# A change to a kernel

A Trainium2 kernel in raw Bass. Each change is traced through the code before it is run; then its result is given, and at the end why.

## The inputs

The reference program's inputs, by name, type and shape:

~~~text
x: float32 [16, 128, 128]
fside_Bx1x1024x16_0: float32 [16, 1, 128, 16]
cond_1024: float32 [16, 128]
L0_cond_W: float32 [128, 128]
L0_cond_fc_bias: float32 [128]
L0_ffn_W1: float32 [512, 128]
L0_ffn_b1: float32 [512]
L0_ffn_W2: float32 [128, 512]
L0_ffn_b2: float32 [128]
L1_cond_Wxz: float32 [128, 128]
L1_cond_bxz: float32 [128]
L1_cond_Whz: float32 [128, 128]
L1_cond_bhz: float32 [128]
L1_cond_Wxr: float32 [128, 128]
L1_cond_bxr: float32 [128]
L1_cond_Whr: float32 [128, 128]
L1_cond_bhr: float32 [128]
L1_cond_Wxh: float32 [128, 128]
L1_cond_bxh: float32 [128]
L1_cond_Whh: float32 [128, 128]
L1_cond_bhh: float32 [128]
L1_cond_Whq: float32 [128, 128]
L1_cond_bhq: float32 [128]
L1_ffn_router_w: float32 [32, 128]
L1_ffn_router_b: float32 [32]
L1_ffn_weights1: float32 [32, 128, 32]
L1_ffn_bias1: float32 [32, 32]
L1_ffn_weights2: float32 [32, 32, 128]
L1_ffn_bias2: float32 [32, 128]
~~~

## The kernel

This version passes the check below. Lines that stand in the diff are not repeated here, as marked.

~~~python
from contextlib import ExitStack
import numpy as np
import concourse.bass as bass
from concourse import mybir
F32 = mybir.dt.float32
BF16 = mybir.dt.bfloat16
F16 = mybir.dt.float16
U32 = mybir.dt.uint32
ALU = mybir.AluOpType
ACT = mybir.ActivationFunctionType
AX = mybir.AxisListType
B, T, C = 16, 128, 128
R = 16
FF = 4 * C
NF = FF // C
E, HE = 32, 32
NE = E * HE // 128
STEPS = 16
K = T // STEPS
N = STEPS * B
EPS = 1e-5
LOW_RANK_SCALE = 1.0 / (C * R)
OFF = 1e30
V_FC, V_COND, V_B1, V_B2, V_BHQ, V_E1 = 0, 1, 1 + B, 1 + B + NF, 2 + B + NF, 3 + B + NF
NV = V_E1 + NE
WXR, WXZ, WXH, WHR, WHZ, WHH, WHQ = range(7)
GATES = 3
def cols(k, n=N):
    return slice(k * n, (k + 1) * n) if isinstance(k, int) else bass.ds(k * n, n)
def build(nc, xT, vT, early, vectors, ffn, gru, gate_bias, consts, expand, router,
          w1, w2, bias2, outT):
    ctx = ExitStack()
    with ctx:
        def sb(name, shape, dt=F32):
            return ctx.enter_context(nc.sbuf_tensor(name, shape, dt))
        def bank(name):
            return ctx.enter_context(nc.psum_tensor(name, [128, 512], F32))
        def sem(name):
            return ctx.enter_context(nc.semaphore(name))
        x_sb = sb("x_sb", [128, B, T])
        v_sb = sb("v_sb", [R, B, C])
        wt_sb = sb("wt_sb", [128, C])
        vec = sb("vec", [128, NV])
        ffn_sb = sb("ffn_sb", [128, 2, FF])
        gru_sb = sb("gru_sb", [128, 7, C])
        gb_sb = sb("gb_sb", [3, 2, GATES, C])
        const_sb = sb("const_sb", [128, 128 + 96 + 3])
        expand_sb = sb("expand_sb", [E, NE * 128])
        router_sb = sb("router_sb", [128, 2, E])
        w1_sb = sb("w1_sb", [128, NE * 128])
        w2_sb = sb("w2_sb", [128, NE, C])
        b2_sb = sb("b2_sb", [96, C])
        weff = sb("weff", [128, B, C])
# ... lines 54 to 74 stand in the diff
        b2part = sb("b2part", [96, 3, C], BF16)
# ... lines 76 to 84 stand in the diff
        pen = sb("pen", [128, 2, 96], BF16)
        penT = sb("penT", [E, N], BF16)
        maskT = sb("maskT", [96, N], BF16)
        res = sb("res", [128, 2, N])
        r_sb = sb("r_sb", [128, 2, B])
        z_sb = sb("z_sb", [128, 2, B])
        cand = sb("cand", [128, 2, B])
        keep = sb("keep", [128, 2, B])
        rh = sb("rh", [128, 2, B])
        zh = sb("zh", [128, 2, B])
        m = sb("m", [128, 2, B])
        rh_p = sb("rh_p", [128, 2, 2, B], F16)
        zh_p = sb("zh_p", [128, 2, 2, B], F16)
        m_p = sb("m_p", [128, 2, 2, B], F16)
        R_bank = [bank("R0"), bank("R1")]
        ZH_bank = [bank("ZH0"), bank("ZH1")]
        F_bank = [bank("F0"), bank("F1")]
        O_bank = bank("O")
        L_bank = bank("L")
        maskT_ps = L_bank[:, 320:320 + N // 2].bitcast(BF16)
        x_in = [sem(f"x_in{i}") for i in range(4)]
        v_in, early_in, vec_in, ffn_in, gru_in = (sem(n) for n in
            ("v_in", "early_in", "vec_in", "ffn_in", "gru_in"))
        gb_in, const_in, expand_in, router_in, w1_in, w2_in, b2_in = (sem(n) for n in
            ("gb_in", "const_in", "expand_in", "router_in", "w1_in", "w2_in", "b2_in"))
        ones_set = sem("ones_set")
        vv_mm, weff_made, pre_mm, pre_made, g_made = (sem(n) for n in
            ("vv_mm", "weff_made", "pre_mm", "pre_made", "g_made"))
        bias_made, asum_made, gamma_mm, thr_step, below_made, wq_made = (sem(n) for n in
            ("bias_made", "asum_made", "gamma_mm", "thr_step", "below_made", "wq_made"))
        gb_step, b2_step, ident_made, expand_made = (sem(n) for n in
            ("gb_step", "b2_step", "ident_made", "expand_made"))
        ffn_hid_mm, ffn_relu, ffn_out_mm, x1_made = (sem(n) for n in
            ("ffn_hid_mm", "ffn_relu", "ffn_out_mm", "x1_made"))
        proj_mm = sem("proj_mm")
        whq_mm, y2_made, logit_mm, logits_made, top_made, idx_made, pen_made = (sem(n) for n in
            ("whq_mm", "y2_made", "logit_mm", "logits_made", "top_made", "idx_made", "pen_made"))
        turn_mm, masks_made, exp_hid_mm, exp_relu, exp_out_mm, res_made, out_sent = (sem(n) for n in
            ("turn_mm", "masks_made", "exp_hid_mm", "exp_relu", "exp_out_mm", "res_made", "out_sent"))
        r_mm, z_mm, cand_mm = sem("r_mm"), sem("z_mm"), sem("cand_mm")
        r_made, z_made, cand_made = sem("r_made"), sem("z_made"), sem("cand_made")
        keep_made, h_made = sem("keep_made"), sem("h_made")
# ... lines 127 to 133 stand in the diff
                par, t = 1 - par, STEPS - 1
            return hist[:, par, t * B:(t + 1) * B]
        @block.sync
        def _(sp):
            sp.dma_start(v_sb[:], vT).then_inc(v_in, 16)
            for i in range(4):
                sp.dma_start(x_sb[:, 4 * i:4 * i + 4, :], xT[:, 4 * i:4 * i + 4, :]).then_inc(x_in[i], 16)
            sp.dma_start(gb_sb[:], gate_bias).then_inc(gb_in, 16)
            sp.dma_start(const_sb[:], consts).then_inc(const_in, 16)
            sp.dma_start(router_sb[:], router).then_inc(router_in, 16)
            sp.dma_start(w2_sb[:], w2).then_inc(w2_in, 16)
            sp.dma_start(b2_sb[:], bias2).then_inc(b2_in, 16)
            def store(f, par):
                sp.wait_ge(res_made, f + 1)
                sp.dma_start(outT[:, cols(f)], res[:, par, :]).then_inc(out_sent, 16)
                sp.wait_ge(out_sent, 16 * f + 16)
            for f in range(K):
                store(f, f % 2)
        @block.gpsimd
# ... lines 153 to 158 stand in the diff
            act.dma_start(vec[:], vectors).then_inc(vec_in, 16)
            act.dma_start(ffn_sb[:], ffn).then_inc(ffn_in, 16)
            act.dma_start(gru_sb[:], gru).then_inc(gru_in, 16)
            act.dma_start(expand_sb[:], expand).then_inc(expand_in, 16)
# ... lines 163 to 169 stand in the diff
                nc.scalar.activation(y_sb[:], L_bank[:, 0:N], ACT.Identity,
# ... lines 171 to 177 stand in the diff
                nc.scalar.activation(g[:].rearrange("p (t b) -> p b t", b=B)[:, 4 * i:4 * i + 4, :],
                                     pre[:, i % 2, :, :], ACT.Gelu).then_inc(g_made, 1)
            for j in range(NF):
                ffn_hidden_relu(0, j)
            def gru_chunk(k, par, experts, ffn):
                for t in range(STEPS):
                    p = t % 2
                    act.wait_ge(r_mm, k * STEPS + t + 1)
                    nc.scalar.activation(r_sb[:, p, :], R_bank[par][:, t * B:(t + 1) * B],
                                         ACT.Sigmoid).then_inc(r_made, 1)
                    act.wait_ge(z_mm, k * STEPS + t + 1)
                    nc.scalar.activation(z_sb[:, p, :], ZH_bank[par][:, t * B:(t + 1) * B],
                                         ACT.Sigmoid).then_inc(z_made, 1)
                    if experts and t == 1:
                        y_evacuate(k - 1)
                    act.wait_ge(cand_mm, k * STEPS + t + 1)
                    nc.scalar.activation(cand[:, p, :], ZH_bank[par][:, N + t * B:N + (t + 1) * B],
                                         ACT.Tanh).then_inc(cand_made, 1)
                    if ffn and t < NF:
                        ffn_hidden_relu(k + 1, t)
                    if experts and 7 <= t < 7 + NE:
                        expert_relu(k - 1, t - 7)
            gru_chunk(0, 0, False, True)
            for k in range(1, K - 1):
                gru_chunk(k, k % 2, True, True)
            gru_chunk(K - 1, (K - 1) % 2, True, False)
            y_evacuate(K - 1)
            for c in range(NE):
                expert_relu(K - 1, c)
        @block.vector
        def _(dve):
            def x1_evacuate(n):
                dve.wait_ge(ffn_out_mm, n + 1)
                nc.vector.scalar_tensor_tensor(
                    out=x1[:, cols(n)].rearrange("p (t b) -> p t b", b=B),
                    in0=O_bank[:, 0:N].rearrange("p (t b) -> p t b", b=B),
                    scalar=vec[:, V_B2:V_B2 + 1],
                    in1=x_sb[:, :, cols(n, STEPS)].rearrange("p b t -> p t b"),
                    op0=ALU.add, op1=ALU.add).then_inc(x1_made, 1)
            def logits(q):
                dve.wait_ge(logit_mm, q + 1)
                nc.vector.tensor_tensor(
                    lg[:], L_bank[:, N:N + 2 * E].rearrange("p (i e) -> p i e", i=2),
                    router_sb[:, 1:2, :].broadcast_to([128, 2, E]), ALU.add).then_inc(logits_made, 1)
            def best_logit(q):
                dve.wait_ge(logits_made, q + 1)
                for i in range(2):
                    nc.vector.max(top[:, i, :], lg[:, i, :]).then_inc(top_made, 1)
            def best_expert(q):
                dve.wait_ge(top_made, 2 * q + 2)
                for i in range(2):
                    nc.vector.max_index(idx[:, i, :], top[:, i, :], lg[:, i, :]).then_inc(idx_made, 1)
            def penalties(q):
                dve.wait_ge(idx_made, 2 * q + 2)
                for i in range(2):
                    nc.vector.tensor_scalar(pen[:, i, :], const_sb[:, 128:224], idx[:, i, 0:1], 1.0,
                                            ALU.is_equal, ALU.subtract).then_inc(pen_made, 1)
            def masks(q):
                dve.wait_ge(turn_mm, q + 1)
                nc.vector.tensor_copy(penT[:], maskT_ps[0:E, :]).then_inc(masks_made, 1)
                nc.vector.tensor_scalar(maskT[:], maskT_ps[0:96, :], 1.0, None, ALU.add).then_inc(masks_made, 1)
            def finish(f, par):
                dve.wait_ge(exp_out_mm, f * NE + NE)
                if not isinstance(f, int) or f >= 2:
                    dve.wait_ge(out_sent, f * 16 - 16)
# ... lines 243 to 248 stand in the diff
            h0 = vec[:, V_COND:V_COND + B]
            nc.vector.tensor_copy(hist[:, 1, (STEPS - 1) * B:N], h0).then_inc(h_made, 1)
            nc.vector.tensor_copy(m_p[:, 0, 0, :], h0).then_inc(m_hi, 1)
            dve.wait_ge(m_hi, 1)
            nc.vector.tensor_tensor(m_p[:, 0, 1, :], h0, m_p[:, 0, 0, :], ALU.subtract).then_inc(m_lo, 1)
            dve.wait_ge(early_in, 16)
            for i in range(4):
                dve.wait_ge(vv_mm, i + 1)
                nc.vector.scalar_tensor_tensor(
                    out=weff[:, 4 * i:4 * i + 4, :],
                    in0=[F_bank[0], F_bank[1], R_bank[0], R_bank[1]][i][:].rearrange("p (b c) -> p b c", b=4),
                    scalar=LOW_RANK_SCALE,
                    in1=wt_sb[:].rearrange("p (o c) -> p o c", o=1).broadcast_to([128, 4, C]),
                    op0=ALU.mult, op1=ALU.add).then_inc(weff_made, 1)
            dve.wait_ge(ffn_in, 16)
            nc.vector.tensor_reduce(asum[:], ffn_sb[:], AX.X, ALU.add,
                                    apply_absolute_value=True).then_inc(asum_made, 1)
            dve.wait_ge(bias_made, 1)
            for i in range(4):
                dve.wait_ge(pre_mm, i + 1)
                if i >= 2:
                    dve.wait_ge(g_made, i - 1)
                nc.vector.tensor_tensor(
                    pre[:, i % 2, :, :],
                    [ZH_bank[0], ZH_bank[1], O_bank, L_bank][i][:].rearrange("p (b t) -> p b t", b=4),
                    seq_bias[:, 4 * i:4 * i + 4].rearrange("p (b o) -> p b o", o=1).broadcast_to([128, 4, T]),
                    ALU.add).then_inc(pre_made, 1)
                if i == 0:
                    dve.wait_ge(gamma_mm, 1)
                    nc.vector.tensor_scalar(gam[:], F_bank[0][:, 0:2], 1.0 / (FF * C), EPS,
                                            ALU.mult, ALU.add).then_inc(thr_step, 1)
                    dve.wait_ge(thr_step, 1)
                    nc.vector.tensor_scalar(thr[:], gam[:], 0.5, None, ALU.mult).then_inc(thr_step, 1)
                    nc.vector.tensor_scalar(nthr[:], gam[:], -0.5, None, ALU.mult).then_inc(thr_step, 1)
                    dve.wait_ge(thr_step, 3)
                if i < 2:
                    nc.vector.tensor_scalar(below[:, i, :], ffn_sb[:, i, :], nthr[:, i:i + 1], None,
                                            ALU.is_lt).then_inc(below_made, 1)
                else:
                    dve.wait_ge(below_made, i - 1)
# ... lines 289 to 298 stand in the diff
            nc.vector.tensor_tensor(gsum[:], flat[:, 0, :], flat[:, 1, :], ALU.add).then_inc(gb_step, 1)
            dve.wait_ge(gb_step, 1)
            nc.vector.tensor_copy(gpart[:, 0, :], gsum[:]).then_inc(gb_step, 1)
            dve.wait_ge(gb_step, 2)
            nc.vector.tensor_tensor(gres[:, 0, :], gsum[:], gpart[:, 0, :], ALU.subtract).then_inc(gb_step, 1)
            dve.wait_ge(gb_step, 3)
            nc.vector.tensor_copy(gpart[:, 1, :], gres[:, 0, :]).then_inc(gb_step, 1)
            dve.wait_ge(gb_step, 4)
            nc.vector.tensor_tensor(gres[:, 1, :], gres[:, 0, :], gpart[:, 1, :], ALU.subtract).then_inc(gb_step, 1)
            dve.wait_ge(gb_step, 5)
            nc.vector.tensor_copy(gpart[:, 2, :], gres[:, 1, :]).then_inc(gb_step, 1)
            pick = const_sb[:, 224:227]
            nc.vector.tensor_scalar(gpick[:, 0, :], gpart[:, 0, :], pick[0:3, 0:1], None, ALU.mult).then_inc(gb_step, 1)
            dve.wait_ge(gb_step, 7)
            nc.vector.scalar_tensor_tensor(out=gpick[:, 1, :], in0=gpart[:, 1, :], scalar=pick[0:3, 1:2],
                                           in1=gpick[:, 0, :], op0=ALU.mult, op1=ALU.add).then_inc(gb_step, 1)
            dve.wait_ge(gb_step, 8)
# ... lines 316 to 328 stand in the diff
                    dve.wait_ge(b2_step, 1)
                    nc.vector.tensor_tensor(b2res[:, 0, :], b2_sb[:], b2part[:, 0, :], ALU.subtract).then_inc(b2_step, 1)
                if t == 8:
                    dve.wait_ge(b2_step, 2)
                    nc.vector.tensor_copy(b2part[:, 1, :], b2res[:, 0, :]).then_inc(b2_step, 1)
                if t == 9:
                    dve.wait_ge(b2_step, 3)
                    nc.vector.tensor_tensor(b2res[:, 1, :], b2res[:, 0, :], b2part[:, 1, :], ALU.subtract).then_inc(b2_step, 1)
                if t == 10:
                    dve.wait_ge(b2_step, 4)
                    nc.vector.tensor_copy(b2part[:, 2, :], b2res[:, 1, :]).then_inc(b2_step, 1)
                if t == 11:
                    dve.wait_ge(b2_step, 5)
# ... lines 342 to 348 stand in the diff
                    step = k * STEPS + t
                    dve.wait_ge(h_made, step + 1)
                    dve.wait_ge(r_made, step + 1)
                    nc.vector.tensor_tensor(rh_p[:, p, 0, :], r_sb[:, p, :], h_old, ALU.mult).then_inc(rh_hi, 1)
                    nc.vector.tensor_tensor(rh[:, p, :], r_sb[:, p, :], h_old, ALU.mult).then_inc(rh_full, 1)
                    dve.wait_ge(rh_hi, step + 1)
                    dve.wait_ge(rh_full, step + 1)
                    nc.vector.tensor_tensor(rh_p[:, p, 1, :], rh[:, p, :], rh_p[:, p, 0, :],
                                            ALU.subtract).then_inc(rh_lo, 1)
                    dve.wait_ge(z_made, step + 1)
                    nc.vector.tensor_tensor(zh_p[:, q, 0, :], z_sb[:, p, :], h_old, ALU.mult).then_inc(zh_hi, 1)
                    nc.vector.tensor_tensor(zh[:, q, :], z_sb[:, p, :], h_old, ALU.mult).then_inc(zh_full, 1)
                    nc.vector.tensor_scalar(keep[:, p, :], z_sb[:, p, :], -1.0, 1.0,
                                            ALU.mult, ALU.add).then_inc(keep_made, 1)
                    dve.wait_ge(zh_hi, step + 1)
                    dve.wait_ge(zh_full, step + 1)
                    nc.vector.tensor_tensor(zh_p[:, q, 1, :], zh[:, q, :], zh_p[:, q, 0, :],
                                            ALU.subtract).then_inc(zh_lo, 1)
                    dve.wait_ge(keep_made, step + 1)
                    dve.wait_ge(cand_made, step + 1)
                    nc.vector.tensor_tensor(m_p[:, q, 0, :], keep[:, p, :], cand[:, p, :], ALU.mult).then_inc(m_hi, 1)
                    nc.vector.tensor_tensor(m[:, q, :], keep[:, p, :], cand[:, p, :], ALU.mult).then_inc(m_full, 1)
                    dve.wait_ge(m_hi, step + 2)
                    dve.wait_ge(m_full, step + 1)
                    nc.vector.tensor_tensor(m_p[:, q, 1, :], m[:, q, :], m_p[:, q, 0, :],
                                            ALU.subtract).then_inc(m_lo, 1)
                    nc.vector.tensor_tensor(h_new, zh[:, q, :], m[:, q, :], ALU.add).then_inc(h_made, 1)
                    if first:
# ... lines 377 to 437 stand in the diff
                for i in range(2):
                    ins = nc.tensor.transpose(maskT_ps[0:96, i * 128:(i + 1) * 128], pen[:, i, :], ident[:])
                ins.then_inc(turn_mm, 1)
            def expert_hidden(q, c):
                if c == 0:
                    pe.wait_ge(masks_made, 2 * q + 2)
# ... lines 444 to 461 stand in the diff
                    ins = mm([F_bank[0], F_bank[1], R_bank[0], R_bank[1]][i][:, (b % 4) * C:(b % 4 + 1) * C],
                             v_sb[:, b, :], v_sb[:, b, :], start=True, stop=True)
                ins.then_inc(vv_mm, 1)
            for i in range(4):
                pe.wait_ge(weff_made, i + 1)
                pe.wait_ge(x_in[i], 16)
                for b in range(4 * i, 4 * i + 4):
                    ins = mm([ZH_bank[0], ZH_bank[1], O_bank, L_bank][i][:, (b % 4) * T:(b % 4 + 1) * T],
                             weff[:, b, :], x_sb[:, b, :], start=True, stop=True)
                ins.then_inc(pre_mm, 1)
                if i == 0:
# ... lines 473 to 479 stand in the diff
            ffn_hidden(0, 1)
            ffn_out(0, 0)
            ffn_hidden(0, 2)
            ffn_out(0, 1)
# ... lines 484 to 490 stand in the diff
            def gru_chunk(k, par, first, experts, ffn, fin):
                for t in range(STEPS):
                    q = t % 2
                    step = k * STEPS + t
                    at = slice(t * B, (t + 1) * B)
                    r_out, z_out = R_bank[par][:, at], ZH_bank[par][:, at]
                    if not (first and t == 0):
                        pe.wait_ge(zh_lo, step)
                        product(r_out, 0, zh_p[:, q, 0, :])
                        product(r_out, 0, zh_p[:, q, 1, :], low=True)
                    pe.wait_ge(m_hi, step + 1)
                    product(r_out, 0, m_p[:, q, 0, :])
                    if not (first and t == 0):
                        product(z_out, 1, zh_p[:, q, 0, :])
                        product(z_out, 1, zh_p[:, q, 1, :], low=True)
                    product(z_out, 1, m_p[:, q, 0, :])
                    pe.wait_ge(m_lo, step + 1)
                    product(r_out, 0, m_p[:, q, 1, :], low=True).then_inc(r_mm, 1)
# ... lines 509 to 516 stand in the diff
                        expert_hidden(k - 1, t - 7)
                    if ffn and t == 15:
                        project(k + 1, 1 - par, 2)
                    pe.wait_ge(z_made, step + 1)
                    pe.wait_ge(rh_hi, step + 1)
                    c_out = ZH_bank[par][:, N + t * B:N + (t + 1) * B]
                    product(c_out, 2, rh_p[:, q, 0, :])
                    pe.wait_ge(rh_lo, step + 1)
# ... lines 525 to 536 stand in the diff
                        project(k + 1, 1 - par, 1)
# ... lines 538 to 544 stand in the diff
                gru_chunk(k, k % 2, False, True, True, True)
            gru_chunk(K - 1, (K - 1) % 2, False, True, False, True)
            pe.wait_ge(h_made, K * STEPS + 1)
            whq(K - 1, (K - 1) % 2)
            router_logits(K - 1)
            turn_masks(K - 1)
            expert_hidden(K - 1, 0)
            expert_hidden(K - 1, 1)
            pe.wait_ge(res_made, K - 1)
            for c in range(NE):
                expert_out(K - 1, c)
                if c + 2 < NE:
                    expert_hidden(K - 1, c + 2)
def kernel(x, fside_Bx1x1024x16_0, cond_1024, L0_cond_W, L0_cond_fc_bias, L0_ffn_W1, L0_ffn_b1,
           L0_ffn_W2, L0_ffn_b2, L1_cond_Wxz, L1_cond_bxz, L1_cond_Whz, L1_cond_bhz, L1_cond_Wxr,
           L1_cond_bxr, L1_cond_Whr, L1_cond_bhr, L1_cond_Wxh, L1_cond_bxh, L1_cond_Whh, L1_cond_bhh,
           L1_cond_Whq, L1_cond_bhq, L1_ffn_router_w, L1_ffn_router_b, L1_ffn_weights1,
           L1_ffn_bias1, L1_ffn_weights2, L1_ffn_bias2):
    import concourse.bacc as bacc
    from concourse.bass_utils import run_bass_kernel_spmd
    a = np.asarray
    f32 = np.float32
    rows = [a(L0_cond_fc_bias)[None], a(cond_1024), a(L0_ffn_b1).reshape(NF, 128), a(L0_ffn_b2)[None],
            a(L1_cond_bhq)[None], a(L1_ffn_bias1).reshape(NE, 128)]
    arrays = {
        "xT": a(x).transpose(2, 0, 1),
        "vT": a(fside_Bx1x1024x16_0)[:, 0].transpose(2, 0, 1),
        "early": a(L0_cond_W).T,
        "vectors": np.concatenate(rows, 0).T,
        "ffn": np.stack([a(L0_ffn_W1).T, a(L0_ffn_W2).T.reshape(NF, 128, C).transpose(1, 0, 2).reshape(128, FF)], 1),
        "gru": np.stack([a(w).T for w in (L1_cond_Wxr, L1_cond_Wxz, L1_cond_Wxh, L1_cond_Whr,
                                          L1_cond_Whz, L1_cond_Whh, L1_cond_Whq)], 1),
        "gate_bias": np.stack([np.stack([np.stack([a(L1_cond_bxr), a(L1_cond_bxz), a(L1_cond_bxh)]),
                                         np.stack([a(L1_cond_bhr), a(L1_cond_bhz), a(L1_cond_bhh)])])] * 3),
        "consts": np.concatenate([np.eye(128, dtype=f32), np.tile(np.arange(E, dtype=f32), (128, 3)),
                                  np.eye(128, 3, dtype=f32)], 1),
        "expand": np.repeat(np.eye(E, dtype=f32), HE, axis=1),
        "router": np.stack([a(L1_ffn_router_w).T, np.stack([a(L1_ffn_router_b)] * 128)], 1),
        "w1": a(L1_ffn_weights1).transpose(1, 0, 2).reshape(C, E * HE),
        "w2": a(L1_ffn_weights2).reshape(NE, 128, C).transpose(1, 0, 2),
        "bias2": np.concatenate([a(L1_ffn_bias2)] * 3, 0),
    }
    arrays = {n: np.ascontiguousarray(v) for n, v in arrays.items()}
    nc = bacc.Bacc("TRN2", target_bir_lowering=False, num_devices=1)
    args = [nc.dram_tensor(n, v.shape, mybir.dt.from_np(v.dtype), kind="ExternalInput").ap()
            for n, v in arrays.items()]
    out = nc.dram_tensor("outT", (C, T * B), F32, kind="ExternalOutput").ap()
    build(nc, *args, out)
    r = run_bass_kernel_spmd(nc, [arrays], core_ids=[0])
    return np.ascontiguousarray(a(r.results[0]["outT"]).reshape(C, T, B).transpose(2, 1, 0))
~~~

## The check

Each version is built for the chip and then run in the instruction-level simulator with its race detector on. The run must end, and the outputs must be finite and agree with the reference within bounds. A version can fail by a data race, a semaphore race, a deadlock, NaN or inf, wrong values, a read of memory that it has not written, or a refusal by the build. The simulator fills memory that was never written with NaN and refuses most reads of bytes that still belong to an earlier tile. The race detector takes semaphore waits and drains, with what follows from them, as order. Queue order serves between TensorE's matmuls and transposes, except in the row-tile case below; on another engine it does not order a compute instruction's write after an earlier compute instruction's read, whatever the distance. It also counts as data races, when nothing orders them, two engines on one PSUM bank and 32-partition quadrant, reads included; two matmuls from different row tiles of one tiling mode into one bank and quadrant; and two Pool instructions in which different Q7 cores both read or both write the same 16 partitions, the cores being counted from each operand's start partition. A wait on an engine's compute instruction covers its earlier compute instructions. Most reads of SBUF or PSUM bytes last written under another tensor's name are refused, padding included.

## Change 1, to the kernel above

~~~diff
--- before.py
+++ after.py
@@ -54,21 +54,29 @@
         seq_bias = sb("seq_bias", [128, B])
         pre = sb("pre", [128, 2, 4, T])
         g = sb("g", [128, T * B])
+        g_hi = sb("g_hi", [128, T * B], F16)
+        g_lo = sb("g_lo", [128, T * B], F16)
         ones = sb("ones", [128, 128])
         ones3 = sb("ones3", [3, N], BF16)
         asum = sb("asum", [128, 2])
         gam = sb("gam", [128, 2])
         thr = sb("thr", [128, 2])
         nthr = sb("nthr", [128, 2])
-        below = sb("below", [128, 2, FF])
-        wq = sb("wq", [128, 2, FF])
+        below = sb("below", [128, 2, FF], F16)
+        wq = sb("wq", [128, 2, FF], F16)
         gsum = sb("gsum", [3, GATES * C])
         gres = sb("gres", [3, 2, GATES * C])
         gpart = sb("gpart", [3, 3, GATES * C], BF16)
         gpick = sb("gpick", [3, 2, GATES * C], BF16)
         gbias3 = sb("gbias3", [3, GATES * C], BF16)
-        w_hi = sb("w_hi", [128, GATES, C], F16)
-        w_lo = sb("w_lo", [128, GATES, C], F16)
+        gru_hi = sb("gru_hi", [128, WHQ, C], F16)
+        gru_lo = sb("gru_lo", [128, WHQ, C], F16)
+        w1_hi = sb("w1_hi", [128, NE * 128], F16)
+        w1_lo = sb("w1_lo", [128, NE * 128], F16)
+        w2_hi = sb("w2_hi", [128, NE, C], F16)
+        w2_lo = sb("w2_lo", [128, NE, C], F16)
+        router_hi = sb("router_hi", [128, E], F16)
+        router_lo = sb("router_lo", [128, E], F16)
         ident = sb("ident", [128, 128], BF16)
         expand_off = sb("expand_off", [E, NE * 128], BF16)
         b2res = sb("b2res", [96, 2, C])
@@ -76,9 +84,15 @@
         b2pick = sb("b2pick", [96, 2, C], BF16)
         bias2_3 = sb("bias2_3", [96, C], BF16)
         x1 = sb("x1", [128, T * B])
-        hid = sb("hid", [128, 4, N])
+        x1_hi = sb("x1_hi", [128, N], F16)
+        x1_lo = sb("x1_lo", [128, N], F16)
+        hid = sb("hid", [128, 2, N])
+        hid_hi = sb("hid_hi", [128, 4, N], F16)
+        hid_lo = sb("hid_lo", [128, 4, N], F16)
         hist = sb("hist", [128, 2, N])
         y_sb = sb("y_sb", [128, N])
+        y_hi = sb("y_hi", [128, N], F16)
+        y_lo = sb("y_lo", [128, N], F16)
         lg = sb("lg", [128, 2, E])
         top = sb("top", [128, 2, 8])
         idx = sb("idx", [128, 2, 8], U32)
@@ -127,7 +141,14 @@
         rh_full, zh_full, m_full = sem("rh_full"), sem("zh_full"), sem("m_full")
         rh_hi, zh_hi, m_hi = sem("rh_hi"), sem("zh_hi"), sem("m_hi")
         rh_lo, zh_lo, m_lo = sem("rh_lo"), sem("zh_lo"), sem("m_lo")
-        w_hi_made, w_lo_made = sem("w_hi_made"), sem("w_lo_made")
+        gru_hi_made, gru_lo_made = sem("gru_hi_made"), sem("gru_lo_made")
+        g0_lo_made = sem("g0_lo_made")
+        w1_hi_made, w2_hi_made, router_hi_made, w_lo_made = (sem(n) for n in
+            ("w1_hi_made", "w2_hi_made", "router_hi_made", "w_lo_made"))
+        g_hi_made, g_lo_made, x1_hi_made, x1_lo_made = (sem(n) for n in
+            ("g_hi_made", "g_lo_made", "x1_hi_made", "x1_lo_made"))
+        ffn_hi, ffn_lo, exp_hi, exp_lo, y_hi_made, y_lo_made = (sem(n) for n in
+            ("ffn_hi", "ffn_lo", "exp_hi", "exp_lo", "y_hi_made", "y_lo_made"))
         block = ctx.enter_context(nc.Block())
         def hist_col(par, t):
             if t < 0:
@@ -153,6 +174,55 @@
         def _(pool):
             nc.gpsimd.memset(ones[:], 1.0).then_inc(ones_set, 1)
             nc.gpsimd.memset(ones3[:], 1.0).then_inc(ones_set, 1)
+            def g_low(n):
+                pool.wait_ge(g_hi_made, n + 1)
+                nc.gpsimd.tensor_tensor(g_lo[:, cols(n)], g[:, cols(n)], g_hi[:, cols(n)],
+                                        ALU.subtract).then_inc(g_lo_made, 1)
+            def x1_low(n):
+                pool.wait_ge(x1_hi_made, n + 1)
+                nc.gpsimd.tensor_tensor(x1_lo[:], x1[:, cols(n)], x1_hi[:], ALU.subtract).then_inc(x1_lo_made, 1)
+            def ffn_low(n, j):
+                pool.wait_ge(ffn_hi, n * NF + j + 1)
+                nc.gpsimd.tensor_tensor(hid_lo[:, j, :], hid[:, j % 2, :], hid_hi[:, j, :],
+                                        ALU.subtract).then_inc(ffn_lo, 1)
+            def y_low(q):
+                pool.wait_ge(y_hi_made, q + 1)
+                nc.gpsimd.tensor_tensor(y_lo[:], y_sb[:], y_hi[:], ALU.subtract).then_inc(y_lo_made, 1)
+            def expert_low(q, c):
+                pool.wait_ge(exp_hi, q * NE + c + 1)
+                nc.gpsimd.tensor_tensor(hid_lo[:, c % 4, :], hid[:, c % 2, :], hid_hi[:, c % 4, :],
+                                        ALU.subtract).then_inc(exp_lo, 1)
+            g_low(1)
+            for j in range(NF):
+                ffn_low(0, j)
+            x1_low(0)
+            def chunk(k, first, experts, ffn, more_g):
+                if ffn:
+                    ffn_low(k + 1, 0)
+                if experts:
+                    y_low(k - 1)
+                if ffn:
+                    for j in range(1, NF):
+                        ffn_low(k + 1, j)
+                    x1_low(k + 1)
+                if more_g:
+                    g_low(k + 2)
+                if first:
+                    for hi_made, full, hi, lo in ((w1_hi_made, w1_sb[:], w1_hi[:], w1_lo[:]),
+                                                  (w2_hi_made, w2_sb[:], w2_hi[:], w2_lo[:]),
+                                                  (router_hi_made, router_sb[:, 0, :], router_hi[:], router_lo[:])):
+                        pool.wait_ge(hi_made, 1)
+                        nc.gpsimd.tensor_tensor(lo, full, hi, ALU.subtract).then_inc(w_lo_made, 1)
+                if experts:
+                    for c in range(NE):
+                        expert_low(k - 1, c)
+            chunk(0, True, False, True, True)
+            for k in range(1, K - 1):
+                chunk(k, False, True, True, k + 2 < K)
+            chunk(K - 1, False, True, False, False)
+            y_low(K - 1)
+            for c in range(NE):
+                expert_low(K - 1, c)
         @block.scalar
         def _(act):
             act.dma_start(wt_sb[:], early).then_inc(early_in, 16)
@@ -163,7 +233,9 @@
             act.dma_start(w1_sb[:], w1).then_inc(w1_in, 16)
             def ffn_hidden_relu(n, j):
                 act.wait_ge(ffn_hid_mm, n * NF + j + 1)
-                nc.scalar.activation(hid[:, j, :], F_bank[j % 2][:, 0:N], ACT.Relu,
+                if j >= 2:
+                    act.wait_ge(ffn_lo, n * NF + j - 1)
+                nc.scalar.activation(hid[:, j % 2, :], F_bank[j % 2][:, 0:N], ACT.Relu,
                                      bias=vec[:, V_B1 + j:V_B1 + j + 1]).then_inc(ffn_relu, 1)
             def y_evacuate(q):
                 act.wait_ge(whq_mm, q + 1)
@@ -171,7 +243,9 @@
                                      bias=vec[:, V_BHQ:V_BHQ + 1]).then_inc(y2_made, 1)
             def expert_relu(q, c):
                 act.wait_ge(exp_hid_mm, q * NE + c + 1)
-                nc.scalar.activation(hid[:, c % 4, :], F_bank[c % 2][:, 0:N], ACT.Relu,
+                if c >= 2:
+                    act.wait_ge(exp_lo, q * NE + c - 1)
+                nc.scalar.activation(hid[:, c % 2, :], F_bank[c % 2][:, 0:N], ACT.Relu,
                                      bias=vec[:, V_E1 + c:V_E1 + c + 1]).then_inc(exp_relu, 1)
             for i in range(4):
                 act.wait_ge(pre_made, i + 1)
@@ -243,6 +317,22 @@
                 nc.vector.scalar_tensor_tensor(out=res[:, par, :], in0=O_bank[:, 0:N], scalar=0.0,
                                                in1=x1[:, cols(f)], op0=ALU.max,
                                                op1=ALU.add).then_inc(res_made, 1)
+            def g_high(n):
+                nc.vector.tensor_copy(g_hi[:, cols(n)], g[:, cols(n)]).then_inc(g_hi_made, 1)
+            def x1_high(n):
+                dve.wait_ge(x1_made, n + 1)
+                nc.vector.tensor_copy(x1_hi[:], x1[:, cols(n)]).then_inc(x1_hi_made, 1)
+            def ffn_high(n, j):
+                dve.wait_ge(ffn_relu, n * NF + j + 1)
+                nc.vector.tensor_copy(hid_hi[:, j, :], hid[:, j % 2, :]).then_inc(ffn_hi, 1)
+            def y_high(q):
+                dve.wait_ge(y2_made, q + 1)
+                nc.vector.tensor_copy(y_hi[:], y_sb[:]).then_inc(y_hi_made, 1)
+            def expert_high(q, c):
+                dve.wait_ge(exp_relu, q * NE + c + 1)
+                if c >= 4:
+                    dve.wait_ge(exp_out_mm, q * NE + c - 3)
+                nc.vector.tensor_copy(hid_hi[:, c % 4, :], hid[:, c % 2, :]).then_inc(exp_hi, 1)
             dve.wait_ge(vec_in, 16)
             nc.vector.tensor_scalar(seq_bias[:], vec[:, V_COND:V_COND + B], vec[:, V_FC:V_FC + 1], None,
                                     ALU.add).then_inc(bias_made, 1)
@@ -289,10 +379,20 @@
                     nc.vector.scalar_tensor_tensor(out=wq[:, i - 2, :], in0=ffn_sb[:, i - 2, :],
                                                    scalar=thr[:, i - 2:i - 1], in1=below[:, i - 2, :],
                                                    op0=ALU.is_gt, op1=ALU.subtract).then_inc(wq_made, 1)
+            dve.wait_ge(g_made, 4)
+            g_high(0)
+            g_high(1)
+            dve.wait_ge(g_hi_made, 1)
+            nc.vector.tensor_tensor(g_lo[:, cols(0)], g[:, cols(0)], g_hi[:, cols(0)],
+                                    ALU.subtract).then_inc(g0_lo_made, 1)
+            ffn_high(0, 0)
             dve.wait_ge(gru_in, 16)
-            nc.vector.tensor_copy(w_hi[:], gru_sb[:, WHR:WHR + GATES, :]).then_inc(w_hi_made, 1)
-            dve.wait_ge(w_hi_made, 1)
-            nc.vector.tensor_tensor(w_lo[:], gru_sb[:, WHR:WHR + GATES, :], w_hi[:], ALU.subtract).then_inc(w_lo_made, 1)
+            nc.vector.tensor_copy(gru_hi[:], gru_sb[:, 0:WHQ, :]).then_inc(gru_hi_made, 1)
+            ffn_high(0, 1)
+            dve.wait_ge(gru_hi_made, 1)
+            nc.vector.tensor_tensor(gru_lo[:], gru_sb[:, 0:WHQ, :], gru_hi[:], ALU.subtract).then_inc(gru_lo_made, 1)
+            ffn_high(0, 2)
+            ffn_high(0, 3)
             dve.wait_ge(gb_in, 16)
             dve.wait_ge(const_in, 16)
             flat = gb_sb[:].rearrange("p s g c -> p s (g c)")
@@ -316,13 +416,21 @@
             nc.vector.scalar_tensor_tensor(out=gbias3[:], in0=gpart[:, 2, :], scalar=pick[0:3, 2:3],
                                            in1=gpick[:, 1, :], op0=ALU.mult, op1=ALU.add).then_inc(gb_step, 1)
             x1_evacuate(0)
+            x1_high(0)
             def router_constants(t):
                 if t == 1:
                     nc.vector.tensor_copy(ident[:], const_sb[:, 0:128]).then_inc(ident_made, 1)
                 if t == 2:
                     dve.wait_ge(expand_in, 16)
                     nc.vector.tensor_scalar(expand_off[:], expand_sb[:], OFF, None, ALU.mult).then_inc(expand_made, 1)
+                if t == 3:
+                    dve.wait_ge(w1_in, 16)
+                    nc.vector.tensor_copy(w1_hi[:], w1_sb[:]).then_inc(w1_hi_made, 1)
+                if t == 4:
+                    dve.wait_ge(w2_in, 16)
+                    nc.vector.tensor_copy(w2_hi[:], w2_sb[:]).then_inc(w2_hi_made, 1)
                 if t == 6:
+                    nc.vector.tensor_copy(router_hi[:], router_sb[:, 0, :]).then_inc(router_hi_made, 1)
                     dve.wait_ge(b2_in, 16)
                     nc.vector.tensor_copy(b2part[:, 0, :], b2_sb[:]).then_inc(b2_step, 1)
                 if t == 7:
@@ -342,7 +450,7 @@
                     for i in range(3):
                         rows = slice(32 * i, 32 * i + 32)
                         nc.vector.tensor_copy(bias2_3[rows, :], b2part[rows, i, :]).then_inc(b2_step, 1)
-            def gru_chunk(k, par, first, experts, ffn, fin):
+            def gru_chunk(k, par, first, experts, ffn, fin, more_g):
                 for t in range(STEPS):
                     p, q = t % 2, (t + 1) % 2
                     h_old, h_new = hist_col(par, t - 1), hist_col(par, t)
@@ -377,61 +485,88 @@
                         router_constants(t)
                     if fin and t == 0:
                         finish(k - 2, par)
+                    if ffn and t < NF:
+                        ffn_high(k + 1, t)
                     if experts:
-                        if t == 2:
+                        if t == 1:
+                            y_high(k - 1)
+                        if t == 3:
                             logits(k - 1)
-                        if t == 3:
                             best_logit(k - 1)
                         if t == 4:
                             best_expert(k - 1)
-                        if t == 5:
                             penalties(k - 1)
                         if t == 6:
                             masks(k - 1)
+                        if 7 <= t < 7 + NE:
+                            expert_high(k - 1, t - 7)
                     if ffn and t == 5:
                         x1_evacuate(k + 1)
+                        x1_high(k + 1)
+                    if more_g and t == 6:
+                        g_high(k + 2)
             dve.wait_ge(router_in, 16)
-            gru_chunk(0, 0, True, False, True, False)
-            gru_chunk(1, 1, False, True, True, False)
+            gru_chunk(0, 0, True, False, True, False, True)
+            gru_chunk(1, 1, False, True, True, False, True)
             for k in range(2, K - 1):
-                gru_chunk(k, k % 2, False, True, True, True)
-            gru_chunk(K - 1, (K - 1) % 2, False, True, False, True)
+                gru_chunk(k, k % 2, False, True, True, True, k + 2 < K)
+            gru_chunk(K - 1, (K - 1) % 2, False, True, False, True, False)
+            y_high(K - 1)
             finish(K - 2, K % 2)
             logits(K - 1)
             best_logit(K - 1)
             best_expert(K - 1)
             penalties(K - 1)
             masks(K - 1)
+            for c in range(NE):
+                expert_high(K - 1, c)
             finish(K - 1, (K - 1) % 2)
         @block.tensor
         def _(pe):
             mm = nc.tensor.matmul
+            def three(out, w_hi, w_lo, a_hi, a_lo, stop, wait_lo=None, shared=False):
+                mm(out, w_lo, a_hi, start=False, stop=False, skip_group_check=shared)
+                mm(out, w_hi, a_hi, start=False, stop=False, skip_group_check=shared)
+                if wait_lo:
+                    pe.wait_ge(*wait_lo)
+                return mm(out, w_hi, a_lo, start=False, stop=stop, skip_group_check=shared)
             def ffn_hidden(n, j):
+                if j == 0:
+                    pe.wait_ge(g_hi_made, n + 1)
+                    if isinstance(n, int) and n == 0:
+                        pe.wait_ge(g0_lo_made, 1)
+                    else:
+                        pe.wait_ge(g_lo_made, n)
                 if j >= 2:
                     pe.wait_ge(ffn_relu, n * NF + j - 1)
-                mm(F_bank[j % 2][:, 0:N], wq[:, 0, j * 128:(j + 1) * 128], g[:, cols(n)],
-                   start=True, stop=True).then_inc(ffn_hid_mm, 1)
+                w = wq[:, 0, j * 128:(j + 1) * 128]
+                mm(F_bank[j % 2][:, 0:N], w, g_hi[:, cols(n)], start=True, stop=False)
+                mm(F_bank[j % 2][:, 0:N], w, g_lo[:, cols(n)], start=False, stop=True).then_inc(ffn_hid_mm, 1)
             def ffn_out(n, j):
-                pe.wait_ge(ffn_relu, n * NF + j + 1)
-                i = mm(O_bank[:, 0:N], wq[:, 1, j * 128:(j + 1) * 128], hid[:, j, :],
-                       start=(j == 0), stop=(j == NF - 1))
+                w = wq[:, 1, j * 128:(j + 1) * 128]
+                pe.wait_ge(ffn_hi, n * NF + j + 1)
+                mm(O_bank[:, 0:N], w, hid_hi[:, j, :], start=(j == 0), stop=False)
+                pe.wait_ge(ffn_lo, n * NF + j + 1)
+                i = mm(O_bank[:, 0:N], w, hid_lo[:, j, :], start=False, stop=(j == NF - 1))
                 if j == NF - 1:
                     i.then_inc(ffn_out_mm, 1)
             def project(n, par, gate):
                 out = [R_bank[par][:, 0:N], ZH_bank[par][:, 0:N], ZH_bank[par][:, N:2 * N]][gate]
-                if gate == 0:
-                    pe.wait_ge(x1_made, n + 1)
                 mm(out, gbias3[:, gate * C:(gate + 1) * C], ones3[:], start=(gate < 2), stop=False,
                    skip_group_check=True)
-                mm(out, gru_sb[:, WXR + gate, :], x1[:, cols(n)], start=False, stop=False,
-                   skip_group_check=True)
+                if gate == 0:
+                    pe.wait_ge(x1_hi_made, n + 1)
+                three(out, gru_hi[:, WXR + gate, :], gru_lo[:, WXR + gate, :], x1_hi[:], x1_lo[:], False,
+                      (x1_lo_made, n + 1) if gate == 0 else None, shared=True)
             def whq(q, par):
                 mm(L_bank[:, 0:N], gru_sb[:, WHQ, :], hist[:, par, :], start=True, stop=True).then_inc(whq_mm, 1)
             def router_logits(q):
-                pe.wait_ge(y2_made, q + 1)
+                pe.wait_ge(y_lo_made, q + 1)
                 for i in range(2):
-                    ins = mm(L_bank[:, N + i * E:N + (i + 1) * E], y_sb[:, i * 128:(i + 1) * 128],
-                             router_sb[:, 0, :], start=True, stop=True)
+                    out, tok = L_bank[:, N + i * E:N + (i + 1) * E], slice(i * 128, (i + 1) * 128)
+                    mm(out, y_lo[:, tok], router_hi[:], start=True, stop=False)
+                    mm(out, y_hi[:, tok], router_hi[:], start=False, stop=False)
+                    ins = mm(out, y_hi[:, tok], router_lo[:], start=False, stop=True)
                 ins.then_inc(logit_mm, 1)
             def turn_masks(q):
                 pe.wait_ge(pen_made, 2 * q + 2)
@@ -444,18 +579,19 @@
                 if c >= 2:
                     pe.wait_ge(exp_relu, q * NE + c - 1)
                 mm(F_bank[c % 2][:, 0:N], expand_off[:, c * 128:(c + 1) * 128], penT[:], start=True, stop=False)
-                mm(F_bank[c % 2][:, 0:N], w1_sb[:, c * 128:(c + 1) * 128], y_sb[:],
-                   start=False, stop=True).then_inc(exp_hid_mm, 1)
+                block_c = slice(c * 128, (c + 1) * 128)
+                three(F_bank[c % 2][:, 0:N], w1_hi[:, block_c], w1_lo[:, block_c], y_hi[:], y_lo[:],
+                      True).then_inc(exp_hid_mm, 1)
             def expert_out(q, c):
-                pe.wait_ge(exp_relu, q * NE + c + 1)
                 if c == 0:
                     mm(O_bank[:, 0:N], bias2_3[:], maskT[:], start=True, stop=False)
-                mm(O_bank[:, 0:N], w2_sb[:, c, :], hid[:, c % 4, :],
-                   start=False, stop=(c == NE - 1)).then_inc(exp_out_mm, 1)
+                pe.wait_ge(exp_hi, q * NE + c + 1)
+                three(O_bank[:, 0:N], w2_hi[:, c, :], w2_lo[:, c, :], hid_hi[:, c % 4, :], hid_lo[:, c % 4, :],
+                      c == NE - 1, (exp_lo, q * NE + c + 1)).then_inc(exp_out_mm, 1)
             def product(out, gate, part, low=False):
                 if not low:
-                    mm(out, w_lo[:, gate, :], part, start=False, stop=False, skip_group_check=True)
-                return mm(out, w_hi[:, gate, :], part, start=False, stop=low, skip_group_check=True)
+                    mm(out, gru_lo[:, WHR + gate, :], part, start=False, stop=False, skip_group_check=True)
+                return mm(out, gru_hi[:, WHR + gate, :], part, start=False, stop=low, skip_group_check=True)
             pe.wait_ge(v_in, 16)
             for i in range(4):
                 for b in range(4 * i, 4 * i + 4):
@@ -473,7 +609,6 @@
                     pe.wait_ge(asum_made, 1)
                     pe.wait_ge(ones_set, 2)
                     mm(F_bank[0][:, 0:2], ones[:], asum[:], start=True, stop=True).then_inc(gamma_mm, 1)
-            pe.wait_ge(g_made, 4)
             pe.wait_ge(wq_made, 2)
             pe.wait_ge(gru_in, 16)
             ffn_hidden(0, 0)
@@ -484,7 +619,7 @@
             ffn_hidden(0, 3)
             ffn_out(0, 2)
             ffn_out(0, 3)
-            pe.wait_ge(w_lo_made, 1)
+            pe.wait_ge(gru_lo_made, 1)
             pe.wait_ge(gb_step, 9)
             for gate in range(GATES):
                 project(0, 0, gate)
@@ -509,8 +644,8 @@
                     product(z_out, 1, m_p[:, q, 1, :], low=True).then_inc(z_mm, 1)
                     if ffn and t < NF:
                         ffn_hidden(k + 1, t)
-                    if ffn and t == 5:
-                        ffn_out(k + 1, 3)
+                    if experts and t == 3:
+                        router_logits(k - 1)
                     if experts and t == 6:
                         turn_masks(k - 1)
                     if experts and 7 <= t < 7 + NE:
@@ -525,12 +660,10 @@
                     product(c_out, 2, rh_p[:, q, 1, :], low=True).then_inc(cand_mm, 1)
                     if experts and t == 0:
                         whq(k - 1, 1 - par)
-                    if experts and t == 1:
-                        router_logits(k - 1)
-                    if fin and t == 2:
+                    if fin and t == 1:
                         pe.wait_ge(res_made, k - 1)
-                    if ffn and 2 <= t < 5:
-                        ffn_out(k + 1, t - 2)
+                    if ffn and 1 <= t < 1 + NF:
+                        ffn_out(k + 1, t - 1)
                     if ffn and t == 6:
                         project(k + 1, 1 - par, 0)
                     if ffn and t == 7:
@@ -538,7 +671,7 @@
                     if experts and 8 <= t < 8 + NE:
                         expert_out(k - 1, t - 8)
             gru_chunk(0, 0, True, False, True, False)
-            for s, n in ((router_in, 16), (ident_made, 1), (expand_made, 1), (w1_in, 16), (w2_in, 16), (b2_step, 8)):
+            for s, n in ((ident_made, 1), (expand_made, 1), (w_lo_made, 3), (b2_step, 8)):
                 pe.wait_ge(s, n)
             gru_chunk(1, 1, False, True, True, False)
             for k in range(2, K - 1):
~~~

### Trace

**Step 1. Hunks in order.**
- SBUF: adds F16 `g_hi/g_lo`, `gru_hi/gru_lo`, `w1_*`, `w2_*`, `router_*`, `x1_*`, `hid_*`, `y_*`. `below` and `wq` become F16. `hid` shrinks from 4 slots to 2.
- Semaphores: `w_hi_made` goes; one is added per hi or lo stage.
- Pool: new subtractions `g_low`, `x1_low`, `ffn_low`, `y_low`, `expert_low`, and the weight low parts.
- ACT: relus write `hid[j % 2]` and wait on `ffn_lo` or `exp_lo` from the third block.
- DVE: new `*_high` copies; a new setup order; logits move to t=3, penalties to t=4; `g_high(k + 2)` at t=6.
- PE: `three`, split products, `project` waits later, `router_logits` at t=3, `ffn_out` at t=1..4, the `res_made` wait at t=1. The `g_made`, `w1_in`, `w2_in`, `router_in` waits go.

Sizes: N=256, K=8, NF=4, NE=8. Growth is some tens of KiB on a total near half the partition, so no sum is needed.

**Step 2. Setup: is there a cycle?**
DVE waits `g_made` 4, does `g_high(0)`, `g_high(1)`, waits `g_hi_made` 1, then writes `g_lo[:, cols(0)]` and increments `g0_lo_made`. PE `ffn_hidden(0,0)` needs `g_hi_made` 1, `g0_lo_made` 1 and `wq_made` 2, all earlier on DVE. ACT relu 0 follows, then `ffn_high(0,0)`, then Pool `ffn_low(0,0)` after `g_low(1)`, which needs `g_hi_made` 2 (already issued). ACT relu 2 waits `ffn_lo` 1; PE `ffn_out(0,0)` waits `ffn_hi` 1 and `ffn_lo` 1, then issues hidden 2, which waits `ffn_relu` 1. Every wait looks backward. `x1_high(0)` follows `x1_evacuate(0)` and its `x1_made` 1 wait; Pool's `x1_low(0)` follows four `ffn_low`; `project(0,0,0)` gets both.

**Step 3. Does dropping PE's `g_made` wait expose a bank?**
`ffn_hidden(0,0)` writes F0, last read by DVE for `gam`; `ffn_out(0,0)` writes O, last read by DVE for `pre` i=2. `g_hi_made` 1 comes from a later DVE instruction, and a wait on it covers the earlier ones. Both reads are ordered before the PE writes.

**Step 4. `hid` with two slots.**
Relu j=0 of chunk k+1, at ACT t=0, has no lo wait. Who last read slot 0? `expert_high(k-2,6)` and `expert_low(k-2,6)`. ACT waits `ffn_hid_mm` from PE `ffn_hidden(k+1,0)`, issued after `expert_out(k-2,7)` at t=15 of chunk k-1. That has `(exp_lo, q * NE + c + 1)`, so all eight expert lows have finished.
The other direction: `expert_relu(k-1,0)` at t=7 needs `ffn_low(k+1,2)` finished. Its trigger `expert_hidden(k-1,0)` comes after `ffn_out(k+1,3)` at t=4, which waits every `ffn_lo`.
Within a run, c=2 waits `exp_lo` q*8+1, which is expert 0, and c=7 waits q*8+6, expert 5. The DVE read of that slot precedes through `exp_hi`. In the last chunk, which has no FFN, `expert_out(K-3,7)` plays the same part.

**Step 5. `hid_hi`, `hid_lo`, four slots.**
`ffn_high(k+1,j)` overwrites slot j, read by `expert_out(k-2,4+j)`. It waits `ffn_relu`, hence `ffn_hid_mm`, which lies after that matmul on PE. `expert_high(q,c)` for c<4 waits `exp_relu`, hence PE at t=7+c, after the `ffn_out` calls ending at t=4. For c=4 it waits `exp_out_mm` q*8+1, which is expert 0; for c=7 q*8+4, expert 3. Pool's reads finish before those matmuls because they wait the lo counts, and Pool's `hid_lo` writes follow `ffn_hi` or `exp_hi`, inheriting the order.

**Step 6. Single-buffered `x1_hi`, `x1_lo`, `y_hi`, `y_lo`.**
`project(k,..,2)` reads `x1_hi` and `x1_lo` as late as t=15 of chunk k-1. `x1_high(k+1)` runs at DVE t=5 of chunk k after `r_made` of that step, which descends from `r_mm`, issued after the project. `x1_low(k+1)` follows `x1_hi_made`. Safe.
`y_hi` is read until `expert_hidden(k-2,7)` at t=14 of chunk k-1. `y_high(k-1)` waits `y2_made`, from ACT after `whq_mm` of PE t=0 in chunk k. `y_sb` itself: Pool's `y_low(k-2)` was awaited by `router_logits(k-2)` before that `whq`. `y_lo` follows `y_hi_made`.

**Step 7. PSUM banks after the moves.**
L: `router_logits` no longer waits `y2_made`, yet `y_lo_made` follows `y_hi_made`, which follows `y2_made`; ACT's read of L is over. `turn_masks` waits `pen_made`, after the DVE read in `logits`. `whq` of the next chunk follows many steps after `masks`.
O: in chunk k, `finish(k-2)` at DVE t=0 gives `res_made` k-1, awaited by PE at t=1 before `ffn_out(k+1,0)`. For k=1 no expert has written O. `expert_out(k-1,0)` at t=8 follows the `x1_hi_made` wait in `project` at t=6, which covers `x1_evacuate`. The final chunk keeps its t=1 wait.
`project` now issues its bias matmul before waiting on x1: it touches only R or ZH of the other parity, last read by ACT a chunk ago from chunk 1 on; in setup `weff_made` 4 covers R0 and R1.
F: `ffn_hidden(k+1,0)` and `(k+1,1)` follow `expert_out(k-2,7)`, which waits `exp_hi`, hence relus 6 and 7.

**Step 8. Steady-state deadlock.**
Pool in chunk k: `ffn_low` 0, `y_low`, `ffn_low` 1..3, `x1_low`, `g_low`, experts. `y_high(k-1)` is at DVE t=1, needing `y_evacuate` at ACT t=1, needing `whq` at PE t=0. ACT relu 3 at t=3 waits `ffn_lo` for j=1, past `y_low`: available. PE `ffn_out` j at t=j+1 needs DVE work of step j. `g_low(k+2)` needs `g_high` at t=6, before the experts at t=7. DVE's t=6 `masks` needs PE `turn_masks` at t=6, fed by t=4 penalties. At chunk 0 Pool's weight lows need DVE t=3, 4, 6. At the end, `expert_high(K-1,4)` waits `expert_out(K-1,0)`, which PE issues before hidden 2. No backward loop.

**Step 9. Counts and first reads.**
`g_lo_made` counts n=1..7, and `ffn_hidden(n)` waits n. `g_high` runs for 0, 1, then k+2 up to 7. `w_lo_made` 3 covers w1, w2, router and, through the hi waits, their DMAs. `gru_hi` holds six matrices, indices 0 to 5; `WHR + gate` reaches 5.

**Step 10. Legality and groups.**
All split matmuls are F16 by F16; `whq` stays F32 by F32; Pool operands are SBUF only, starting at partition 0, so its cores do not cross. The Trainium PSUM page says a start clears the bank's bits; in `router_logits` the i=0 triple ends before i=1 starts. `project` gate 2 still relies on gate 1's clear.

**Step 11. Values.**
`wq` is ternary, exact in F16. Splits keep roughly 22 bits, and only lo-by-lo terms are dropped. The -1e30 penalty passes the relu to 0 before F16. Could `hid` or `x1` exceed 65504? The input scale is not printed; sums over 128 and 512 of ordinary values stay far below. Router ties remain a small risk.

**Step 12. Forecast.**
No fault found. The riskiest new access is ACT's unguarded write of `hid[0]` at j=0, closed, once experts have run, by `(exp_lo, q * NE + c + 1)` in `expert_out` ahead of the next `ffn_hidden`. Residual doubt is F16 range and a router flip. A pass is expected.

Verdict before the run: it passes the check (chance of passing: 87 in 100).

### Result

The version passed the check.

## Why change 1 passed

A near version failed with a semaphore race:

~~~text
SemaphoreRace: PE (I-4760) waits for semaphore $175 g_lo_made >= 1, which can be met by DVE (I-1436) (incremented it to 1) and also by Pool (I-91) (incremented it to 2): on hardware the wait may pass after either.
~~~

From that version to this one (the hunks that bear on the fault; 3 others are left out):

~~~diff
--- before.py
+++ after.py
@@ -143,4 +143,5 @@
         rh_lo, zh_lo, m_lo = sem("rh_lo"), sem("zh_lo"), sem("m_lo")
         gru_hi_made, gru_lo_made = sem("gru_hi_made"), sem("gru_lo_made")
+        g0_lo_made = sem("g0_lo_made")
         w1_hi_made, w2_hi_made, router_hi_made, w_lo_made = (sem(n) for n in
             ("w1_hi_made", "w2_hi_made", "router_hi_made", "w_lo_made"))
@@ -384,5 +385,5 @@
             dve.wait_ge(g_hi_made, 1)
             nc.vector.tensor_tensor(g_lo[:, cols(0)], g[:, cols(0)], g_hi[:, cols(0)],
-                                    ALU.subtract).then_inc(g_lo_made, 1)
+                                    ALU.subtract).then_inc(g0_lo_made, 1)
             ffn_high(0, 0)
             dve.wait_ge(gru_in, 16)
@@ -524,14 +525,17 @@
         def _(pe):
             mm = nc.tensor.matmul
-            def three(out, w_hi, w_lo, a_hi, a_lo, start, stop, wait_lo=None):
-                mm(out, w_lo, a_hi, start=start, stop=False, skip_group_check=True)
-                mm(out, w_hi, a_hi, start=False, stop=False, skip_group_check=True)
+            def three(out, w_hi, w_lo, a_hi, a_lo, stop, wait_lo=None, shared=False):
+                mm(out, w_lo, a_hi, start=False, stop=False, skip_group_check=shared)
+                mm(out, w_hi, a_hi, start=False, stop=False, skip_group_check=shared)
                 if wait_lo:
                     pe.wait_ge(*wait_lo)
-                return mm(out, w_hi, a_lo, start=False, stop=stop, skip_group_check=True)
+                return mm(out, w_hi, a_lo, start=False, stop=stop, skip_group_check=shared)
             def ffn_hidden(n, j):
                 if j == 0:
                     pe.wait_ge(g_hi_made, n + 1)
-                    pe.wait_ge(g_lo_made, n + 1)
+                    if isinstance(n, int) and n == 0:
+                        pe.wait_ge(g0_lo_made, 1)
+                    else:
+                        pe.wait_ge(g_lo_made, n)
                 if j >= 2:
                     pe.wait_ge(ffn_relu, n * NF + j - 1)
~~~

The weakest place is the first low part of `g`. DVE writes `g_lo[:, cols(0)]`, while Pool writes the other blocks through `g_low(n)`. DVE signals with `.then_inc(g0_lo_made, 1)`; every `g_low` increments `g_lo_made`. PE waits `g0_lo_made` 1 for n = 0 and otherwise `pe.wait_ge(g_lo_made, n)`. Pool alone increments `g_lo_made`, from `g_low(1)` to `g_low(7)`, so value n means block n.

In the near version both engines incremented `g_lo_made`, and PE waited `n + 1`. Pool's `g_low(1)` waits only for `g_hi_made` 2, which DVE reaches before its own subtraction; nothing orders the two increments. The message says exactly this: `g_lo_made >= 1` can be met by DVE (I-1436) and also by Pool (I-91). Had Pool come first, PE could have read `g_lo[:, cols(0)]` before DVE wrote it (not run).

The deciding rule comes from the message: a wait must not be one that an increment of one engine can meet and also an increment of another, with nothing ordering the two. The separate semaphore removes it. The other differing lines, `three` with its `shared` flag and its calls, have no part in that message.

On a chip. No chip run of this version is shown, and a pass in the simulator leaves that open.

The trace in hindsight. The forecast was right. Steps 2 and 9 came nearest: step 2 has DVE increment `g0_lo_made`, and step 9 counts "`g_lo_made` counts n=1..7". Neither asks whether two engines could meet one wait, the point on which the near version failed, so the main risk was closed by count only.

Step 1 is false in "Growth is some tens of KiB": the net is 18048 bytes per partition, about 17.6 KiB. Its "one is added per hi or lo stage" is not exact either: the three weight lows share `w_lo_made`, and the low part of `g` has two semaphores, `g0_lo_made` and `g_lo_made`. The recounted waits in steps 4, 5, 8 and 9 agree with the code.

Step 11 rested on a guess about the unprinted input scale; the pass settles F16 range and router choice for the test inputs only. Step 12's riskiest-access pick, `hid[0]` at j=0, is closed by the `exp_lo` wait once experts have run; before that the `ffn_lo` wait in `ffn_out` closes it.

To carry over. When work on one buffer is split between two engines, check for each semaphore that only one engine's compute instructions increment it, or that each increment a wait does not count is ordered after that wait or after the increments it counts, before trusting the counts in its waits.
